# A change to a kernel

A Trainium2 kernel in raw Bass. Each change is traced through the code before it is run; then its result is given, and at the end why.

## The inputs

From the reference program:

~~~python
kernel_name = 'mk_decoder_postln_d1_seqx_r4_8e2ea2'
~~~

The reference program's inputs, by name, type and shape:

~~~text
x: float32 [32, 256, 256]
ctx_1024: float32 [32, 77, 256]
L0_attn_w_qkv: float32 [256, 768]
L0_attn_b_qkv: float32 [768]
L0_attn_w_proj: float32 [256, 256]
L0_attn_b_proj: float32 [256]
L0_xattn_w_q: float32 [256, 1024]
L0_xattn_w_k: float32 [256, 1024]
L0_xattn_w_v: float32 [256, 1024]
L0_xattn_w_o: float32 [1024, 256]
L0_ffn_k0: bool [512, 1024]
L0_ffn_k1: bool [1024, 1024]
L0_ffn_k2: bool [1024, 256]
L0_ffn_s0: float32 []
L0_ffn_s1: float32 []
L0_ffn_s2: float32 []
~~~

## The kernel

This version passes the check below. Parts that the changes do not touch are left out, as marked.

~~~python
from contextlib import ExitStack
import concourse.bass as bass
from concourse import mybir
F32 = mybir.dt.float32
F32R = mybir.dt.float32r
F16 = mybir.dt.float16
BF16 = mybir.dt.bfloat16
U8 = mybir.dt.uint8
ALU = mybir.AluOpType
ACT = mybir.ActivationFunctionType
AX_X = mybir.AxisListType.X
P = 128
# ... lines 13 to 15 left out
def nth(i, per, k):
    return i * per + k
def decoder_layer(nc, x, ctx, w_qkv, b_qkv, w_proj, b_proj, w_q, w_k, w_v, w_o, k0, k1, k2, s0, s1, s2, out):
    B, S, D = x.shape
    SK = ctx.shape[1]
    H = 16
    HD = D // H
    XD = w_q.shape[1] // H
    F = k1.shape[0]
    KD = D // P
    TB = S // P
    NP = H // 2
    KX = w_q.shape[1] // P
    KF = F // P
# ... lines 30 to 32 left out
    ROW_M = 3 * HD
    KST = ROW_M + 1
    NQ = D // HD // 2
    with ExitStack() as stack:
        def sb(name, shape, dt):
            return stack.enter_context(nc.sbuf_tensor(name, shape, dt))
        def sem(name):
            return stack.enter_context(nc.semaphore(name))
        wqkv_h = sb("wqkv_h", [P, KD, 3 * D], F32R)
        wqkv_l = sb("wqkv_l", [P, KD, 3 * D], F32R)
# ... lines 43 to 46 left out
        wk = sb("wk", [P, KD, H * XD], F32)
        wv = sb("wv", [P, KD, H * XD], F32)
        wo_h = sb("wo_h", [P, KX, D], F32R)
        wo_l = sb("wo_l", [P, KX, D], F32R)
        w0 = sb("w0", [P, KD, F], F16)
        w1 = sb("w1", [P, KF, F], F16)
# ... lines 53 to 56 left out
        ident = sb("ident", [P, P], F32)
# ... lines 58 to 65 left out
        x_in = sb("x_in", [P, TB, D], F32)
        xb = sb("xb", [P, TB, D], F32)
        xt_h = sb("xt_h", [P, KD, S], F32R)
        xt_l = sb("xt_l", [P, KD, S], F32R)
        low = sb("low", [P, KX, S], F32R)
        q2_l = low
        high = sb("high", [P, KX, S], F32R)
# ... lines 73 to 79 left out
        qk_h = probs_flat[:, 0:4 * S].bitcast(F32R).rearrange("p (m t) -> p m t", m=4)
        qk_l = probs_flat[:, 4 * S:8 * S].bitcast(F32R).rearrange("p (m t) -> p m t", m=4)
        o_h = sb("o_h", [P, KD, S], F32R)
        o_l = sb("o_l", [P, KD, S], F32R)
        x1 = sb("x1", [P, TB, D], F32)
        c_in = sb("c_in", [SK, D], F32)
        ct = sb("ct", [P, KD, SK + 1], F32)
# ... lines 87 to 90 left out
        o_raw = o2[:, 0:4, :]
# ... lines 92 to 94 left out
        x2 = sb("x2", [P, TB, D], F32)
        x2t_h = sb("x2t_h", [P, KD, S], F16)
        x2t_l = sb("x2t_l", [P, KD, S], F16)
        r0_h = sb("r0_h", [P, KF, S], F16)
        r0_l = sb("r0_l", [P, KF, S], F16)
        r1_h = sb("r1_h", [P, KF, S], F16)
        r1_l = sb("r1_l", [P, KF, S], F16)
# ... lines 102 to 104 left out
        row_max2 = sb("row_max2", [P, TB, P], F32)
        inv_s = row_max2[:].rearrange("p b h -> p (b h)")
        head_rows = sb("head_rows", [P, S], F32R)
        neg_max = head_rows[0:H, :]
        neg_max2 = head_rows
        inv_h = head_rows
        stats = sb("stats", [P, 3, TB, 6], F32)
        mv = sb("mv", [P, 3, TB, 2], F32)
        var_eps = sb("var_eps", [P, 3, TB], F32)
        rstd = sb("rstd", [P, 3, TB], F32)
        ps = stack.enter_context(nc.psum_tensor("ps", [P, 8, 512], F32))
        w_in = [sem(f"w_in{n}") for n in range(4)]
        wkv_in = sem("wkv_in")
        kb_in = sem("kb_in")
        small_in = sem("small_in")
        x_loaded = sem("x_loaded")
        c_loaded = sem("c_loaded")
# ... lines 122 to 128 stand in the diff
        w_high = sem("w_high")
        w_low = sem("w_low")
        w_bin = sem("w_bin")
        coef = sem("coef")
        pe_xt, pe_qk, pe_v, pe_x2t, pe_ct, pe_k2, pe_v2 = (sem("pe_" + n) for n in "xt qk v x2t ct k2 v2".split())
        pe_sq, pe_mt, pe_st, pe_pv, pe_pj, pe_x1t = (sem("pe_" + n) for n in "sq mt st pv pj x1t".split())
        pe_q2, pe_sq2, pe_mt2, pe_st2, pe_pv2, pe_iv, pe_wo = (
            sem("pe_" + n) for n in "q2 sq2 mt2 st2 pv2 iv wo".split())
        pe_z0, pe_z1, pe_z2 = (sem("pe_" + n) for n in "z0 z1 z2".split())
        a_xt, a_qk, a_x2t, a_ct, a_k2, a_v2, a_nm, a_p, a_o, a_oh, a_x1t, a_q2, a_nm2, a_p2, a_o2, a_ih, a_o2h, a_r0, a_r1 = (
            sem("a_" + n) for n in "xt qk x2t ct k2 v2 nm p o oh x1t q2 nm2 p2 o2 ih o2h r0 r1".split())
        d_xt, d_qk, d_v, d_x2t, d_k2, d_v2, d_mx, d_rc, d_on, d_ol, d_y1, d_x1, d_x1t, d_q2, d_mx2, d_is, d_il = (
            sem("d_" + n) for n in "xt qk v x2t k2 v2 mx rc on ol y1 x1 x1t q2 mx2 is il".split())
        d_o2, d_o2l, d_y2, d_x2, d_r0, d_r1, d_y3, d_out = (
            sem("d_" + n) for n in "o2 o2l y2 x2 r0 r1 y3 out".split())
        d_bn = [sem(f"d_bn{n}") for n in range(3)]
        d_ag = [sem(f"d_ag{n}") for n in range(3)]
        g_xb, g_p = sem("g_xb"), sem("g_p")
        passed_dve, passed_pool = sem("passed_dve"), sem("passed_pool")
        g_ve = [sem(f"g_ve{n}") for n in range(3)]
        g_rs = [sem(f"g_rs{n}") for n in range(3)]
# ... lines 150 to 152 left out
        def column_pieces(n, stage, dst):
            if n:
                return [(stage, dst[:])]
            pieces = [(stage[:, :, 2 * D:], dst[:, :, 2 * D:])]
            for kk in range(KD):
                for m in range(2 * KD):
                    src = stage[:, kk, (m // 2) * D:(m // 2 + 1) * D].rearrange("p (n e d) -> p e d n", e=2, d=HD)
# ... lines 160 to 167 stand in the diff
        kb1 = probs[:].rearrange("p a b -> p (a b)").bitcast(U8).rearrange("p (k n) -> p k n", k=KF)
        o2_flat = o2[:].rearrange("p a b -> p (a b)")
        stage_qkv = o2_flat[:, 0:KD * 3 * D].rearrange("p (k n) -> p k n", k=KD)
        stage_p = o2_flat[:, KD * 3 * D:].rearrange("p (k n) -> p k n", k=KD)
        stage_q = o2_flat.rearrange("p (k n) -> p k n", k=KD)
        stage_o = probs_flat.rearrange("p (k n) -> p k n", k=KX)
        split = ((stage_qkv, wqkv_h, wqkv_l), (stage_p, wp_h, wp_l), (stage_q, wq_h, wq_l), (stage_o, wo_h, wo_l))
        @block.sync
        def _(sp):
            sp.dma_start(x_in[:], x[0].rearrange("(b p) d -> p b d", p=P)).then_inc(x_loaded, 16)
            sp.dma_start(c_in[:], ctx[0]).then_inc(c_loaded, 16)
            sp.dma_start(stage_qkv, w_qkv.rearrange("(k p) n -> p k n", p=P)).then_inc(w_in[0], 16)
            sp.dma_start(stage_p, w_proj.rearrange("(k p) n -> p k n", p=P)).then_inc(w_in[1], 16)
            for m in range(2 * KD):
                src = b_qkv[(m // 2) * D:(m // 2 + 1) * D].rearrange("(p e d) -> e d p", e=2, d=HD)[m % 2]
                sp.dma_start(bias_qk[:, m:m + 1], src, allow_slow_non_contiguous=True).then_inc(small_in, 16)
            for b in range(TB):
                sp.dma_start(bias_v[:, b, :], b_qkv[2 * D:3 * D].partition_broadcast(P)).then_inc(small_in, 16)
# ... lines 186 to 191 left out
            sp.dma_start(wk[:], w_k.rearrange("(k p) n -> p k n", p=P)).then_inc(wkv_in, 16)
# ... lines 193 to 198 left out
            def load(j):
                sp.wait_ge(pe_xt, nth(j, 1, 0))
                sp.wait_ge(g_xb, nth(j, 1, 0))
                sp.wait_ge(pe_ct, nth(j, 1, 0))
                sp.dma_start(x_in[:], x_rows[bass.ds(j * S, S), :].rearrange("(b p) d -> p b d", p=P))\
                  .then_inc(x_loaded, 16)
                sp.dma_start(c_in[:], ctx_rows[bass.ds(j * SK, SK), :]).then_inc(c_loaded, 16)
            def head_stacks(j):
                sp.wait_ge(a_qk, nth(j, 4, 4))
                sp.dma_start(qk_d[0], qk_h.bitcast(F32)).then_inc(qk_saved, 16)
                sp.wait_ge(d_qk, nth(j, 4, 4))
                sp.dma_start(qk_d[1], qk_l.bitcast(F32)).then_inc(qk_saved, 16)
                sp.wait_ge(qk_saved, nth(j, 32, 32))
                for dst, at, both, one, done in ((q_st, 0, HD, 0, q_stacked), (k_st, KD, 0, 2 * HD, k_stacked)):
                    for e in range(2):
                        src = qk_d[:, :, at + e, :].rearrange("a (d p) t -> (a d) p t", p=NP)
                        r = 64 * e + both
                        sp.dma_start(dst[r:r + 2 * HD, :, :].bitcast(F32), src).then_inc(done, 16)
                        r = 64 * e + one
                        sp.dma_start(dst[r:r + HD, :, :].bitcast(F32), src[0:HD]).then_inc(done, 16)
            def attention(i, first, f, more=True):
                if more:
                    load(i + 1)
                sp.wait_ge(a_nm, nth(i, 1, 1))
                sp.wait_ge(q_stacked, nth(i, 64, 64))
                for e in range(2):
                    sp.dma_start(q_st[64 * e + ROW_M:64 * e + ROW_M + 1, :, :].bitcast(F32),
# ... lines 226 to 236 stand in the diff
                    head_stacks(i + 1)
            def store(f):
                sp.wait_ge(d_out, nth(f, 2, 2))
# ... lines 240 to 243 left out
            with sp.Fori(1, B - 1) as i:
                attention(i, False, i - 1)
            attention(B - 1, False, B - 2, more=False)
            store(B - 1)
            sp.wait_ge(stored, 16 * B)
        @block.gpsimd
        def _(pool):
            pool.memset(ident[:], 0.0).then_inc(const_pool, 1)
# ... lines 252 to 260 left out
            pool.affine_select(out=head_row[:], in_=head_row[:], compare_op=ALU.is_equal, fill=0.0, base=0,
                               pattern=[[-1, 4], [-32, 4], [0, SK + 1]], channel_multiplier=1).then_inc(const_pool, 1)
# ... lines 263 to 270 left out
            def biased(j):
                pool.wait_ge(x_loaded, nth(j, 16, 16))
                pool.tensor_tensor(xb[:], x_in[:], bias_p[:], ALU.add).then_inc(g_xb, 1)
            def attention(i, first, f, more=True):
                for n in range(NP):
                    pool.wait_ge(a_p, nth(i, NP, n + 1))
# ... lines 277 to 286 left out
            def inverse_deviation(n, i):
                pool.wait_ge(d_ag[n], nth(i, 2, 2))
                pool.sem_inc(passed_pool, 1)
                pool.tensor_scalar(var_eps[:, n, :], mv[:, n, :, 1], EPS, None, ALU.add).then_inc(g_ve[n], 1)
# ... lines 291 to 294 left out
            with pool.Fori(1, B - 1) as i:
                attention(i, False, i - 1)
            attention(B - 1, False, B - 2, more=False)
            inverse_deviation(2, B - 1)
        @block.scalar
        def _(act):
            for n, (stage, high_part, _) in enumerate(split):
                act.wait_ge(w_in[n], 16)
                pieces = column_pieces(n, stage, high_part)
                for src, dst in pieces:
# ... lines 305 to 341 stand in the diff
                        act.wait_ge(pe_pv, nth(i, NP, n - 1))
                    b = 4 + 2 * (n % 2)
                    act.activation(pr[:, n % 2, :, :], ps[:, b:b + 2, P:512], ACT.Exp, scale=SELF_SCALE)\
                       .then_inc(a_p, 1)
                    if n in (5, NP - 1):
                        m = n // 6
                        act.wait_ge(pe_pv, nth(i, NP, 4 * m + 4))
                        act.activation(o_raw[:, 2 * m:2 * m + 2, :], ps[:, 2 + m, :], ACT.Copy).then_inc(a_o, 1)
# ... lines 350 to 356 stand in the diff
                act.activation(o_h[:, 1, :], o_c[:, 1, :], ACT.Copy).then_inc(a_oh, 1)
                act.wait_ge(pe_x1t, nth(i, 1, 1))
                act.activation(xt_h[:], ps[:, 6, :], ACT.Copy).then_inc(a_x1t, 1)
                for u in range(4):
                    act.wait_ge(pe_q2, nth(i, 4, u + 1))
                    act.activation(q2_h[:, 2 * u:2 * u + 2, :], ps[:, 6 + u % 2, :], ACT.Copy).then_inc(a_q2, 1)
                act.wait_ge(pe_mt2, nth(i, 1, 1))
                act.activation(neg_max2[:], ps[:, 2, 0:S], ACT.Copy, scale=-1.0).then_inc(a_nm2, 1)
                if more:
                    transposed_x(i + 1)
                for u in range(5):
                    if u < 4:
                        for e in range(2):
                            act.wait_ge(pe_st2, nth(i, 8, 2 * u + e + 1))
                            if u >= 2:
# ... lines 372 to 382 stand in the diff
                    queries_keys(i + 1, 1)
                for u in range(4):
                    act.wait_ge(d_o2, nth(i, 4, u + 1))
                    act.activation(high[:, 2 * u:2 * u + 2, :], o2[:, 2 * u:2 * u + 2, :], ACT.Copy)\
                       .then_inc(a_o2h, 1)
            def transposed_x2(f):
                act.wait_ge(pe_x2t, nth(f, 1, 1))
                act.activation(x2t_h[:], ps[:, 3, :], ACT.Copy).then_inc(a_x2t, 1)
            transposed_x(0)
            queries_keys(0, 0)
            queries_keys(0, 1)
            attention(0, True, None)
            with act.Fori(1, B - 1) as i:
                attention(i, False, i - 1)
# ... lines 397 to 405 stand in the diff
            dve.memset(v[:], 1.0).then_inc(const_dve, 1)
            dve.memset(kbd_h[:].bitcast(F32), 0.0).then_inc(const_dve, 1)
            dve.memset(row_max2[:], 0.0).then_inc(const_dve, 1)
# ... lines 409 to 431 left out
            dve.tensor_tensor(w0[:], kb0[:, 0:KD, :], kb0[:, KD:2 * KD, :], ALU.subtract).then_inc(w_bin, 1)
            dve.tensor_scalar(w1[:], kb1, ffn_coef[:, 1:2], ffn_coef[:, 2:3], ALU.mult, ALU.add).then_inc(w_bin, 1)
            dve.tensor_scalar(w2[:], kb2, 2.0, -1.0, ALU.mult, ALU.add).then_inc(w_bin, 1)
            dve.wait_ge(w_bin, 1)
            dve.tensor_scalar(w0[:], w0[:], ffn_coef[:, 0:1], None, ALU.mult).then_inc(w_bin, 1)
# ... lines 437 to 441 left out
            def layer_norm_stats(n, y, i):
                for b in range(TB):
                    dve.bn_stats(stats[:, n, b, :], y[:, b, :]).then_inc(d_bn[n], 1)
                for b in range(TB):
                    dve.wait_ge(d_bn[n], nth(i, 2, b + 1))
                    dve.sem_inc(passed_dve, 1)
                    dve.bn_aggr(mv[:, n, b, :], stats[:, n, b, :]).then_inc(d_ag[n], 1)
            def layer_norm_apply(n, dst, y, done, i):
                dve.wait_ge(g_rs[n], nth(i, 1, 1))
# ... lines 451 to 459 stand in the diff
                bank = 4 + h % 4
                for b, keys in enumerate((slice(0, P), slice(S, 2 * S))):
                    k = 2 * h + b
                    width = (b + 1) * P
                    if not (isinstance(i, int) and i == 0 and k < 4):
                        dve.wait_ge(d_mx, nth(i, 2 * H, k - 3))
                    dve.sem_inc(passed_dve, 1)
                    dve.tensor_tensor_reduce(out=junk[:, h % 2, b * P:b * P + width], in0=ps[:, bank, keys],
                                             in1=causal[:, b * P:b * P + width], scale=1.0, scalar=LOWEST,
                                             op0=ALU.add, op1=ALU.max, accum_out=row_max[:, b, h:h + 1])\
                       .then_inc(d_mx, 1)
            def transposed_x(j):
                dve.wait_ge(a_xt, nth(j, 1, 1))
                dve.tensor_tensor(xt_l[:].rearrange("p a b -> p (a b)"), ps[:, 3, :],
# ... lines 474 to 489 stand in the diff
            def self_output_low(i, m):
                dve.wait_ge(a_oh, nth(i, 2, m + 1))
                dve.tensor_tensor(o_l[:, m, :], o_c[:, m, :], o_h[:, m, :].bitcast(F32), ALU.subtract).then_inc(d_ol, 1)
            def attention(i, first, f, first_f=False, more=True):
                for n in range(2):
                    for e in range(2):
# ... lines 496 to 521 stand in the diff
                dve.tensor_copy(v2[:, 512:1024], ps[0:SK, 7, :]).then_inc(d_v2, 1)
                dve.wait_ge(pe_pj, nth(i, 1, 1))
                dve.tensor_tensor(x1[:].rearrange("p a b -> p (a b)"), ps[:, 4, :],
                                  xb[:].rearrange("p a b -> p (a b)"), ALU.add).then_inc(d_y1, 1)
                dve.wait_ge(d_y1, nth(i, 1, 1))
                layer_norm_stats(0, x1, i)
                layer_norm_apply(0, x1, x1, d_x1, i)
                dve.wait_ge(a_x1t, nth(i, 1, 1))
                dve.tensor_tensor(xt_l[:].rearrange("p a b -> p (a b)"), ps[:, 6, :],
                                  xt_h[:].rearrange("p a b -> p (a b)").bitcast(F32), ALU.subtract).then_inc(d_x1t, 1)
                for u in range(5):
                    if u < 4:
                        dve.wait_ge(a_q2, nth(i, 4, u + 1))
                        dve.tensor_tensor(q2_l[:, 2 * u:2 * u + 2, :].rearrange("p a b -> p (a b)"), ps[:, 6 + u % 2, :],
                                          q2_h[:, 2 * u:2 * u + 2, :].rearrange("p a b -> p (a b)").bitcast(F32),
                                          ALU.subtract).then_inc(d_q2, 1)
                    if u >= 1:
                        for t in (2 * u - 2, 2 * u - 1):
                            dve.wait_ge(pe_sq2, nth(i, KX, t + 1))
                            at = 64 * (t % 2) + t // 2
                            dve.tensor_reduce(row_max2[:, :, at:at + 33:32],
                                              ps[:, 4 + t % 2, :].rearrange("p (b e k) -> p b e k", b=2, e=2)[:, :, :, 0:SK],
                                              AX_X, ALU.max).then_inc(d_mx2, 1)
                if more:
                    transposed_x(i + 1)
                if not first:
                    ffn_sum(f, first_f)
# ... lines 549 to 553 left out
                if more:
                    queries_keys(i + 1, 0)
                    queries_keys(i + 1, 1)
                for u in range(5):
# ... lines 558 to 562 left out
                    if u < 2 and more:
                        queries_keys(i + 1, u + 2)
                    if u >= 1:
                        dve.wait_ge(a_o2h, nth(i, 4, u))
                        dve.tensor_tensor(low[:, 2 * u - 2:2 * u, :], o2[:, 2 * u - 2:2 * u, :],
                                          high[:, 2 * u - 2:2 * u, :].bitcast(F32), ALU.subtract).then_inc(d_o2l, 1)
# ... lines 569 to 575 stand in the diff
                layer_norm_apply(1, x2, x2, d_x2, i)
            def transposed_x2(f):
                dve.wait_ge(a_x2t, nth(f, 1, 1))
                dve.tensor_tensor(x2t_l[:].rearrange("p a b -> p (a b)"), ps[:, 3, :],
                                  x2t_h[:].rearrange("p a b -> p (a b)"), ALU.subtract).then_inc(d_x2t, 1)
            def ffn_sum(f, first_f):
                if not first_f:
                    dve.wait_ge(stored, nth(f, 16, 0))
                for b in range(TB):
                    dve.wait_ge(pe_z2, nth(f, 2, b + 1))
                    dve.scalar_tensor_tensor(y3[:, b, :], ps[:, b, 0:D], ffn_coef[:, 3:4], x2[:, b, :],
                                             ALU.mult, ALU.add).then_inc(d_y3, 1)
                dve.wait_ge(d_y3, nth(f, 2, 2))
# ... lines 589 to 592 left out
            for m in range(4):
                queries_keys(0, m)
            self_values(0)
            attention(0, True, None)
            attention(1, False, 0, first_f=True)
            with dve.Fori(2, B - 1) as i:
                attention(i, False, i - 1)
# ... lines 600 to 608 stand in the diff
        def _(pe):
            pe.wait_ge(const_pool, 14)
# ... lines 611 to 614 left out
            def transposes(src, bank, i, done):
                for kk in range(KD):
                    for b in range(TB):
# ... lines 618 to 626 stand in the diff
            def tokens_by_weights(dst, a_h, a_l, b, w_h, w_l, cols, blocks):
                rows = slice(b * P, (b + 1) * P)
                for kk in range(blocks):
                    for n, (a, w) in enumerate(((a_h, w_h), (a_l, w_h), (a_h, w_l))):
# ... lines 631 to 662 stand in the diff
                    pe.wait_ge(d_r1, nth(f, 4, 4))
                rows = slice(b * P, (b + 1) * P)
                for kk in range(KF):
                    pe.matmul(ps[:, b, 0:D], r1_h[:, kk, rows], w2[:, kk, :], start=kk == 0, stop=False)
                    last = pe.matmul(ps[:, b, 0:D], r1_l[:, kk, rows], w2[:, kk, :], start=False, stop=kk == KF - 1)
                last.then_inc(pe_z2, 1)
            def transposed_x2(f):
                pe.wait_ge(d_x2, nth(f, 2, 2))
                transposes(x2, 3, f, pe_x2t)
            def scores_by_query(i, h):
                if h >= 4:
                    pe.wait_ge(d_mx, nth(i, 2 * H, 2 * (h - 3)))
                rows = slice(64 * (h % 2), 64 * (h % 2) + ROW_M)
                for b in range(TB):
                    last = pe.matmul(ps[:, 4 + h % 4, b * S:(b + 1) * S], q_st[rows, h // 2, b * P:(b + 1) * P],
                                     k_st[rows, h // 2, :], start=True, stop=True)
                last.then_inc(pe_sq, 1)
            def scores_by_key(i, n):
                if n >= 2:
                    pe.wait_ge(a_p, nth(i, NP, n - 1))
                for e in range(2):
                    rows = slice(64 * e, 64 * e + KST)
# ... lines 685 to 688 left out
            def values(i, n):
                pe.wait_ge(g_p, nth(i, NP, n + 1))
                for e in range(2):
# ... lines 692 to 694 left out
                    rows = slice(32 * j, 32 * j + 32)
# ... lines 696 to 700 left out
            def cross_scores_by_query(i, t):
                if t >= 2:
                    pe.wait_ge(d_mx2, nth(i, KX, t - 1))
# ... lines 704 to 707 left out
            def cross_scores_by_key(i, u):
                if u >= 2:
                    pe.wait_ge(a_p2, nth(i, 8, 2 * u - 2))
                for e in range(2):
                    rows = slice(64 * e, 64 * e + 64)
                    for t in (2 * u, 2 * u + 1):
                        dst = ps[0:SK, 4 + 2 * (u % 2) + e, (t % 2) * S:(t % 2 + 1) * S]
                        pe.matmul(dst, kbd_h[:, t, e, 0:SK], q2_h[:, t, :], start=True, stop=False)
                        pe.matmul(dst, kbd_h[:, t, e, 0:SK], q2_l[:, t, :], start=False, stop=False)
                        pe.matmul(dst, k2_l[rows, t, 0:SK], q2_h[rows, t, :], start=False, stop=False)
                        last = pe.matmul(dst, head_row[:, t // 2, 2 * (t % 2) + e, 0:SK], neg_max2[:],
                                         start=False, stop=True)
                    last.then_inc(pe_st2, 1)
            def cross_values(i, u):
# ... lines 722 to 724 left out
                for t in (2 * u, 2 * u + 1):
                    for e in range(2):
                        p = probs[0:SK, 2 * (u % 2) + e, (t % 2) * S:(t % 2 + 1) * S]
                        pe.matmul(ps[64 * e:64 * e + 64, 2, (t % 2) * S:(t % 2 + 1) * S],
                                  v2[:, (2 * t + e) * XD:(2 * t + e + 1) * XD], p, start=True, stop=True)
                for t in (2 * u, 2 * u + 1):
                    for e in range(2):
                        p = probs[0:SK, 2 * (u % 2) + e, (t % 2) * S:(t % 2 + 1) * S]
                        j = (2 * t + e) % 4
# ... lines 734 to 750 stand in the diff
                if u >= 2:
                    pe.wait_ge(d_o2, nth(i, 4, u - 1))
                for t in (2 * u, 2 * u + 1):
                    dst = ps[:, 2 + u % 2, (t % 2) * S:(t % 2 + 1) * S]
                    seam = (2 * t + 1) * (SK + 1)
                    pair = head_row[:].rearrange("p u j k -> p (u j k)")[:, seam - XD:seam + XD]
# ... lines 757 to 804 stand in the diff
                                         start=kk == 0, stop=kk == KD - 1)
                    last.then_inc(pe_v2, 1)
                pe.wait_ge(a_oh, nth(i, 2, 2))
                pe.wait_ge(d_ol, nth(i, 2, 2))
                for b in range(TB):
                    last = tokens_by_weights(ps[:, 4, b * D:(b + 1) * D], o_h, o_l, b, wp_h, wp_l, slice(0, D), KD)
# ... lines 811 to 821 stand in the diff
                    if u < 4:
                        if u >= 2:
# ... lines 824 to 853 stand in the diff
                spread_inverse(i, 0)
                spread_inverse(i, 1)
                if more:
# ... lines 857 to 875 stand in the diff
            with pe.Fori(2, B - 1) as i:
                attention(i, False, i - 1)
# ... lines 878 to 886 stand in the diff
        "L0_xattn_w_k", "L0_xattn_w_v", "L0_xattn_w_o", "L0_ffn_k0", "L0_ffn_k1", "L0_ffn_k2", "L0_ffn_s0",
        "L0_ffn_s1", "L0_ffn_s2"]
def kernel(**inputs):
# ... lines 890 to 895 left out
    for name in _INS:
        a = _np.ascontiguousarray(inputs[name])
        arrays[f"in_{name}"] = a
        args.append(nc.dram_tensor(f"in_{name}", a.shape, _mybir.dt.from_np(a.dtype), kind="ExternalInput").ap())
    shape = tuple(inputs["x"].shape)
    args.append(nc.dram_tensor("out_0", shape, _mybir.dt.float32, kind="ExternalOutput").ap())
# ... lines 902 to 904 left out
~~~

## The check

Each version is built for the chip and then run in the instruction-level simulator with its race detector on. The run must end, and the outputs must be finite and agree with the reference within bounds. A version can fail by a data race, a semaphore race, a deadlock, NaN or inf, wrong values, a read of memory that it has not written, or a refusal by the build. The simulator fills memory that was never written with NaN and refuses most reads of bytes that still belong to an earlier tile. The race detector takes semaphore waits and drains, with what follows from them, as order. Queue order serves between TensorE's matmuls and transposes, except in the row-tile case below; on another engine it does not order a compute instruction's write after an earlier compute instruction's read, whatever the distance. It also counts as data races, when nothing orders them, two engines on one PSUM bank and 32-partition quadrant, reads included; two matmuls from different row tiles of one tiling mode into one bank and quadrant; and two Pool instructions in which different Q7 cores both read or both write the same 16 partitions, the cores being counted from each operand's start partition. A wait on an engine's compute instruction covers its earlier compute instructions. Most reads of SBUF or PSUM bytes last written under another tensor's name are refused, padding included.

## Change 1, to the kernel above

~~~diff
--- before.py
+++ after.py
@@ -122,7 +122,7 @@
         q_stacked = sem("q_stacked")
         k_stacked = sem("k_stacked")
         max_stacked = sem("max_stacked")
-        o_packed = sem("o_packed")
+        o_packed = [sem(f"o_packed{m}") for m in range(KD)]
         stored = sem("stored")
         const_pool = sem("const_pool")
         const_dve = sem("const_dve")
@@ -160,8 +160,7 @@
                     pieces.append((src[:, m % 2], dst[:, kk, m * P:(m + 1) * P].rearrange("p (d n) -> p d n", n=NP)))
             return pieces
         qk_d = nc.dram_tensor("qk_scratch", [2, P, 2 * KD, S], F32, kind="Internal").ap()
-        o_d = nc.dram_tensor("o_scratch", [KD, 2, P, S], F32, kind="Internal").ap()
-        qk_saved, o_saved = sem("qk_saved"), sem("o_saved")
+        qk_saved = sem("qk_saved")
         block = stack.enter_context(nc.Block())
         kb0 = r0_h[:].rearrange("p a b -> p (a b)").bitcast(U8).rearrange("p (k n) -> p k n", k=2 * KD)
         kb2 = r0_l[:].rearrange("p a b -> p (a b)").bitcast(U8)[:, 0:KF * D].rearrange("p (k n) -> p k n", k=KF)
@@ -226,11 +225,10 @@
                                  neg_max[e::2, :].bitcast(F32)).then_inc(max_stacked, 16)
                 for m in range(KD):
                     sp.wait_ge(a_o, nth(i, 2, m + 1))
-                    sp.dma_start(o_d[m].rearrange("e p t -> p e t"), o_raw[:, 2 * m:2 * m + 2, :]).then_inc(o_saved, 16)
-                    sp.wait_ge(o_saved, nth(i, 32, 16 * m + 16))
-                    rows = o_d[m].rearrange("e (r two) t -> two (e r) t", two=2)
                     for part, dst in ((1, s_c), (0, o_c)):
-                        sp.dma_start(dst[:, m, :], rows[part]).then_inc(o_packed, 16)
+                        for e in range(2):
+                            sp.dma_start(dst[64 * e:64 * e + 64, m, :], o_raw[part::2, 2 * m + e, :])\
+                              .then_inc(o_packed[m], 16)
                 if not first:
                     store(f)
                 if more:
@@ -305,37 +303,37 @@
                     last = act.activation(dst, src, ACT.Copy)
                 last.then_inc(w_high, 1)
             act.wait_ge(small_in, 16 * 11)
-            def relu(z, r_h, pe_z, done, low_done, f, u):
+            def relu(bank, r_h, pe_z, done, f, u):
                 act.wait_ge(pe_z, nth(f, 4, u + 1))
-                act.activation(r_h[:, 2 * u:2 * u + 2, :], ps[:, u % 2, :], ACT.Relu).then_inc(done, 1)
+                act.activation(r_h[:, 2 * u:2 * u + 2, :], ps[:, bank, :], ACT.Relu).then_inc(done, 1)
             def transposed_x(j):
                 act.wait_ge(pe_xt, nth(j, 1, 1))
                 act.activation(xt_h[:], ps[:, 3, :], ACT.Copy).then_inc(a_xt, 1)
+                act.wait_ge(pe_ct, nth(j, 1, 1))
+                act.activation(ct[:, :, 0:SK], ps[:, 2, 2 * P:].rearrange("p (k t) -> p k t", k=2)[:, :, 0:SK],
+                               ACT.Copy).then_inc(a_ct, 1)
             def queries_keys(j, u):
                 act.wait_ge(pe_qk, nth(j, 2, u + 1))
                 for m in (2 * u, 2 * u + 1):
-                    act.activation(qk_h[:, m, :], ps[:, 6 + u, (m % 2) * S:(m % 2 + 1) * S], ACT.Identity,
+                    act.activation(qk_h[:, m, :], ps[:, 4 + u, (m % 2) * S:(m % 2 + 1) * S], ACT.Identity,
                                    bias=bias_qk[:, m:m + 1]).then_inc(a_qk, 1)
             def attention(i, first, f, more=True):
-                act.wait_ge(pe_ct, nth(i, 1, 1))
-                act.activation(ct[:, :, 0:SK], ps[:, 2, 0:2 * P].rearrange("p (k t) -> p k t", k=2)[:, :, 0:SK],
-                               ACT.Copy).then_inc(a_ct, 1)
                 for n in range(2):
                     act.wait_ge(pe_k2, nth(i, 2, n + 1))
-                    src = ps[:, 6 + n, :].rearrange("p (m t) -> p m t", m=4)
+                    src = ps[:, 4 + n, :].rearrange("p (m t) -> p m t", m=4)
                     for e in range(2):
                         act.activation(kbd_h[64 * e:64 * e + 64, 4 * n:4 * n + 4, e, 0:SK],
                                        src[64 * e:64 * e + 64, :, 0:SK], ACT.Copy).then_inc(a_k2, 1)
                 if not first:
                     transposed_x2(f)
                     for u in range(4):
-                        relu(ps, r0_h, pe_z0, a_r0, d_r0, f, u)
-                    relu(ps, r1_h, pe_z1, a_r1, d_r1, f, 0)
-                    relu(ps, r1_h, pe_z1, a_r1, d_r1, f, 1)
+                        relu(u, r0_h, pe_z0, a_r0, f, u)
+                    relu(0, r1_h, pe_z1, a_r1, f, 0)
+                    relu(1, r1_h, pe_z1, a_r1, f, 1)
                 act.wait_ge(pe_mt, nth(i, 1, 1))
                 act.activation(neg_max[:], ps[0:H, 2, 0:S], ACT.Copy, scale=-1.0).then_inc(a_nm, 1)
                 if not first:
-                    relu(ps, r1_h, pe_z1, a_r1, d_r1, f, 2)
+                    relu(0, r1_h, pe_z1, a_r1, f, 2)
                 for n in range(NP):
                     act.wait_ge(pe_st, nth(i, NP, n + 1))
                     if n >= 2:
@@ -350,7 +348,7 @@
                 act.wait_ge(d_on, nth(i, 2, 1))
                 act.activation(o_h[:, 0, :], o_c[:, 0, :], ACT.Copy).then_inc(a_oh, 1)
                 if not first:
-                    relu(ps, r1_h, pe_z1, a_r1, d_r1, f, 3)
+                    relu(1, r1_h, pe_z1, a_r1, f, 3)
                 act.wait_ge(pe_v2, nth(i, 2, 1))
                 act.activation(v2[:, 0:512], ps[0:SK, 5, :], ACT.Copy).then_inc(a_v2, 1)
                 act.wait_ge(d_on, nth(i, 2, 2))
@@ -372,11 +370,11 @@
                                 act.wait_ge(pe_pv2, nth(i, 4, u - 1))
                             act.activation(probs[0:SK, 2 * (u % 2) + e, :], ps[0:SK, 4 + 2 * (u % 2) + e, :],
                                            ACT.Exp, scale=CROSS_SCALE).then_inc(a_p2, 1)
+                    if u == 4 and more:
+                        queries_keys(i + 1, 0)
                     if u >= 1:
                         act.wait_ge(pe_pv2, nth(i, 4, u))
                         act.activation(o2[:, 2 * u - 2:2 * u, :], ps[:, 2, :], ACT.Copy).then_inc(a_o2, 1)
-                if more:
-                    queries_keys(i + 1, 0)
                 act.wait_ge(d_is, nth(i, 1, 1))
                 act.activation(inv_h[:], inv_s, ACT.Copy).then_inc(a_ih, 1)
                 if more:
@@ -397,9 +395,9 @@
             attention(B - 1, False, B - 2, more=False)
             transposed_x2(B - 1)
             for u in range(4):
-                relu(ps, r0_h, pe_z0, a_r0, d_r0, B - 1, u)
+                relu(u, r0_h, pe_z0, a_r0, B - 1, u)
             for u in range(4):
-                relu(ps, r1_h, pe_z1, a_r1, d_r1, B - 1, u)
+                relu(u % 2, r1_h, pe_z1, a_r1, B - 1, u)
         @block.vector
         def _(dve):
             dve.memset(k_st[:].bitcast(F32), 1.0).then_inc(const_dve, 1)
@@ -451,9 +449,9 @@
                 for b in range(TB):
                     dve.tensor_scalar(dst[:, b, :], y[:, b, :], mv[:, n, b, 0:1], rstd[:, n, b:b + 1],
                                       ALU.subtract, ALU.mult).then_inc(done, 1)
-            def relu_low(r_h, r_l, high_done, done, f, u):
+            def relu_low(bank, r_h, r_l, high_done, done, f, u):
                 dve.wait_ge(high_done, nth(f, 4, u + 1))
-                dve.scalar_tensor_tensor(r_l[:, 2 * u:2 * u + 2, :], ps[:, u % 2, :].rearrange("p (a t) -> p a t", a=2),
+                dve.scalar_tensor_tensor(r_l[:, 2 * u:2 * u + 2, :], ps[:, bank, :].rearrange("p (a t) -> p a t", a=2),
                                          0.0, r_h[:, 2 * u:2 * u + 2, :], ALU.max, ALU.subtract).then_inc(done, 1)
             def self_max(i, h):
                 dve.wait_ge(pe_sq, nth(i, H, h + 1))
@@ -474,16 +472,16 @@
                                   xt_h[:].rearrange("p a b -> p (a b)").bitcast(F32), ALU.subtract).then_inc(d_xt, 1)
             def queries_keys(j, m):
                 dve.wait_ge(a_qk, nth(j, 4, 2 * (m // 2) + 2))
-                dve.scalar_tensor_tensor(qk_l[:, m, :], ps[:, 6 + m // 2, (m % 2) * S:(m % 2 + 1) * S],
+                dve.scalar_tensor_tensor(qk_l[:, m, :], ps[:, 4 + m // 2, (m % 2) * S:(m % 2 + 1) * S],
                                          bias_qk[:, m:m + 1], qk_h[:, m, :].bitcast(F32),
                                          ALU.add, ALU.subtract).then_inc(d_qk, 1)
             def self_values(j):
                 dve.wait_ge(pe_v, nth(j, 1, 1))
                 dve.tensor_tensor(v[:, :, :, 0::2].rearrange("p b h d -> p (b h) d"),
-                                  ps[:, 5, :].rearrange("p (m d) -> p m d", d=HD),
+                                  ps[:, 6, :].rearrange("p (m d) -> p m d", d=HD),
                                   bias_v[:].rearrange("p b (h d) -> p (b h) d", d=HD), ALU.add).then_inc(d_v, 1)
             def self_output(i, m):
-                dve.wait_ge(o_packed, nth(i, 64, 32 * m + 32))
+                dve.wait_ge(o_packed[m], nth(i, 64, 64))
                 dve.reciprocal(s_c[:, m, :], s_c[:, m, :]).then_inc(d_rc, 1)
                 dve.wait_ge(d_rc, nth(i, 2, m + 1))
                 dve.tensor_tensor(o_c[:, m, :], o_c[:, m, :], s_c[:, m, :], ALU.mult).then_inc(d_on, 1)
@@ -496,26 +494,26 @@
                         dve.wait_ge(a_k2, nth(i, 4, 2 * n + e + 1))
                         rows = slice(64 * e, 64 * e + 64)
                         dve.tensor_tensor(k2_l[rows, 4 * n:4 * n + 4, 0:SK],
-                                          ps[:, 6 + n, :].rearrange("p (m t) -> p m t", m=4)[rows, :, 0:SK],
+                                          ps[:, 4 + n, :].rearrange("p (m t) -> p m t", m=4)[rows, :, 0:SK],
                                           kbd_h[rows, 4 * n:4 * n + 4, e, 0:SK].bitcast(F32), ALU.subtract)\
                            .then_inc(d_k2, 1)
                 if not first:
                     transposed_x2(f)
                     for u in range(4):
-                        relu_low(r0_h, r0_l, a_r0, d_r0, f, u)
+                        relu_low(u, r0_h, r0_l, a_r0, d_r0, f, u)
                 for h in range(10):
                     self_max(i, h)
                 if not first:
-                    relu_low(r1_h, r1_l, a_r1, d_r1, f, 0)
+                    relu_low(0, r1_h, r1_l, a_r1, d_r1, f, 0)
                 for h in range(10, H):
                     self_max(i, h)
                 if not first:
-                    relu_low(r1_h, r1_l, a_r1, d_r1, f, 1)
-                    relu_low(r1_h, r1_l, a_r1, d_r1, f, 2)
+                    relu_low(1, r1_h, r1_l, a_r1, d_r1, f, 1)
+                    relu_low(0, r1_h, r1_l, a_r1, d_r1, f, 2)
                 self_output(i, 0)
                 self_output_low(i, 0)
                 if not first:
-                    relu_low(r1_h, r1_l, a_r1, d_r1, f, 3)
+                    relu_low(1, r1_h, r1_l, a_r1, d_r1, f, 3)
                 self_output(i, 1)
                 self_output_low(i, 1)
                 dve.wait_ge(pe_v2, nth(i, 2, 2))
@@ -569,7 +567,7 @@
                 if more:
                     self_values(i + 1)
                 dve.wait_ge(pe_wo, nth(i, 1, 1))
-                dve.tensor_tensor(x2[:].rearrange("p a b -> p (a b)"), ps[:, 4, :],
+                dve.tensor_tensor(x2[:].rearrange("p a b -> p (a b)"), ps[:, 7, :],
                                   x1[:].rearrange("p a b -> p (a b)"), ALU.add).then_inc(d_y2, 1)
                 dve.wait_ge(d_y2, nth(i, 1, 1))
                 layer_norm_stats(1, x2, i)
@@ -600,9 +598,9 @@
             attention(B - 1, False, B - 2, more=False)
             transposed_x2(B - 1)
             for u in range(4):
-                relu_low(r0_h, r0_l, a_r0, d_r0, B - 1, u)
+                relu_low(u, r0_h, r0_l, a_r0, d_r0, B - 1, u)
             for u in range(4):
-                relu_low(r1_h, r1_l, a_r1, d_r1, B - 1, u)
+                relu_low(u % 2, r1_h, r1_l, a_r1, d_r1, B - 1, u)
             ffn_sum(B - 1, False)
             ffn_norm(B - 1)
         @block.tensor
@@ -618,9 +616,11 @@
                         last = pe.transpose(ps[:, bank, kk * S + b * P:kk * S + (b + 1) * P],
                                             src[:, b, kk * P:(kk + 1) * P], ident[:])
                 last.then_inc(done, 1)
-            def weights_by_tokens(dst, w_h, w_l, cols, a_h, a_l):
-                for kk in range(KD):
-                    for n, (w, a) in enumerate(((w_h, a_h), (w_h, a_l), (w_l, a_h))):
+            def weights_by_tokens(dst, w_h, w_l, cols, a_h, a_l, low_ready=None):
+                for n, (w, a) in enumerate(((w_h, a_h), (w_l, a_h), (w_h, a_l))):
+                    if n == 2 and low_ready:
+                        pe.wait_ge(*low_ready)
+                    for kk in range(KD):
                         last = pe.matmul(dst, w[:, kk, cols], a[:, kk, :], start=kk == 0 and n == 0,
                                          stop=kk == KD - 1 and n == 2)
                 return last
@@ -631,32 +631,31 @@
                         last = pe.matmul(dst, a[:, kk, rows], w[:, kk, cols], start=kk == 0 and n == 0,
                                          stop=kk == blocks - 1 and n == 2)
                 return last
-            def hidden(f, w, blocks, a_h, a_l, m):
-                for kk in range(blocks):
-                    pe.matmul(ps[:, (m // 2) % 2, (m % 2) * S:(m % 2 + 1) * S], w[:, kk, m * P:(m + 1) * P],
-                              a_h[:, kk, :], start=kk == 0, stop=False)
-                    last = pe.matmul(ps[:, (m // 2) % 2, (m % 2) * S:(m % 2 + 1) * S], w[:, kk, m * P:(m + 1) * P],
-                                     a_l[:, kk, :], start=False, stop=kk == blocks - 1)
-                return last
-            def layer0(f, u, first_f):
+            def layer0(f, u):
                 if u == 0:
                     pe.wait_ge(a_x2t, nth(f, 1, 1))
-                    pe.wait_ge(d_x2t, nth(f, 1, 1))
-                if u < 2:
-                    if not first_f:
-                        pe.wait_ge(d_y3, nth(f, 2, u - 1))
-                else:
-                    pe.wait_ge(d_r0, nth(f, 4, u - 1))
-                hidden(f, w0, KD, x2t_h, x2t_l, 2 * u)
-                hidden(f, w0, KD, x2t_h, x2t_l, 2 * u + 1).then_inc(pe_z0, 1)
-            def layer1(f, m):
+                for half, x2t in enumerate((x2t_h, x2t_l)):
+                    if u == 0 and half == 1:
+                        pe.wait_ge(d_x2t, nth(f, 1, 1))
+                    if u == 3 and half == 0:
+                        pe.wait_ge(d_x2t, nth(f, 1, 1))
+                    for m in (2 * u, 2 * u + 1):
+                        for kk in range(KD):
+                            last = pe.matmul(ps[:, u, (m % 2) * S:(m % 2 + 1) * S], w0[:, kk, m * P:(m + 1) * P],
+                                             x2t[:, kk, :], start=half == 0 and kk == 0, stop=half == 1 and kk == KD - 1)
+                last.then_inc(pe_z0, 1)
+            def layer1(f, q):
+                m, part = q // 4, q % 4
                 u = m // 2
-                if m == 0:
+                if q == 0:
                     pe.wait_ge(d_r0, nth(f, 4, 4))
-                if m % 2 == 0 and u >= 2:
+                if q % 8 == 0 and u >= 2:
                     pe.wait_ge(d_r1, nth(f, 4, u - 1))
-                last = hidden(f, w1, KF, r0_h, r0_l, m)
-                if m % 2:
+                for kk in (2 * part, 2 * part + 1):
+                    dst = ps[:, u % 2, (m % 2) * S:(m % 2 + 1) * S]
+                    pe.matmul(dst, w1[:, kk, m * P:(m + 1) * P], r0_h[:, kk, :], start=kk == 0, stop=False)
+                    last = pe.matmul(dst, w1[:, kk, m * P:(m + 1) * P], r0_l[:, kk, :], start=False, stop=kk == KF - 1)
+                if q % 8 == 7:
                     last.then_inc(pe_z1, 1)
             def layer2(f, b):
                 if b == 0:
@@ -734,17 +733,23 @@
                         last = pe.matmul(ps[32 * j:32 * j + 32, 3, 0:S], sum_col[:, u, :], p,
                                          start=u == 0, stop=u == 3)
                 last.then_inc(pe_pv2, 1)
-            def queries_keys(j):
-                pe.wait_ge(a_xt, nth(j, 1, 1))
-                pe.wait_ge(d_xt, nth(j, 1, 1))
-                for m in range(4):
-                    last = weights_by_tokens(ps[:, 6 + m // 2, (m % 2) * S:(m % 2 + 1) * S], wqkv_h, wqkv_l,
+            def transposed_inputs(j):
+                pe.wait_ge(x_loaded, nth(j, 16, 16))
+                transposes(x_in, 3, j, pe_xt)
+                pe.wait_ge(c_loaded, nth(j, 16, 16))
+                for kk in range(KD):
+                    last = pe.transpose(ps[:, 2, (2 + kk) * P:(2 + kk) * P + SK], c_in[:, kk * P:(kk + 1) * P],
+                                        ident[0:SK, 0:SK])
+                last.then_inc(pe_ct, 1)
+            def queries_keys(j, u):
+                for m in (2 * u, 2 * u + 1):
+                    last = weights_by_tokens(ps[:, 4 + m // 2, (m % 2) * S:(m % 2 + 1) * S], wqkv_h, wqkv_l,
                                              slice(m * P, (m + 1) * P), xt_h, xt_l)
                     if m % 2:
                         last.then_inc(pe_qk, 1)
             def self_values(j):
                 for b in range(TB):
-                    last = tokens_by_weights(ps[:, 5, b * D:(b + 1) * D], xt_h, xt_l, b, wqkv_h, wqkv_l,
+                    last = tokens_by_weights(ps[:, 6, b * D:(b + 1) * D], xt_h, xt_l, b, wqkv_h, wqkv_l,
                                              slice(2 * D, 3 * D), KD)
                 last.then_inc(pe_v, 1)
             def spread_inverse(i, u):
@@ -757,48 +762,46 @@
                     pe.matmul(dst, pair, inv_h[:], start=True, stop=False)
                     last = pe.matmul(dst, pair, inv_l[:], start=False, stop=True)
                 last.then_inc(pe_iv, 1)
+            LEAD = 0
             def attention(i, first, f, first_f=False, more=True):
-                pe.wait_ge(c_loaded, nth(i, 16, 16))
-                for kk in range(KD):
-                    last = pe.transpose(ps[:, 2, kk * P:kk * P + SK], c_in[:, kk * P:(kk + 1) * P], ident[0:SK, 0:SK])
-                last.then_inc(pe_ct, 1)
                 pe.wait_ge(a_ct, nth(i, 1, 1))
                 pe.wait_ge(d_qk, nth(i, 4, 4))
                 for m in range(KX):
                     for kk in range(KD):
-                        last = pe.matmul(ps[:, 6 + m // 4, (m % 4) * P:(m % 4) * P + SK], wk[:, kk, m * P:(m + 1) * P],
+                        last = pe.matmul(ps[:, 4 + m // 4, (m % 4) * P:(m % 4) * P + SK], wk[:, kk, m * P:(m + 1) * P],
                                          ct[:, kk, 0:SK], start=kk == 0, stop=kk == KD - 1)
                     if m % 4 == 3:
                         last.then_inc(pe_k2, 1)
                 if not first:
                     transposed_x2(f)
+                    if not first_f:
+                        pe.wait_ge(d_y3, nth(f, 2, 0))
                     for u in range(4):
-                        layer0(f, u, first_f)
+                        layer0(f, u)
                 pe.wait_ge(q_stacked, nth(i, 64, 64))
                 pe.wait_ge(k_stacked, nth(i, 64, 64))
+                pe.wait_ge(d_k2, nth(i, 4, 4))
                 pe.wait_ge(d_v, nth(i, 1, 1))
-                pe.wait_ge(d_k2, nth(i, 4, 4))
                 for h in range(H):
                     scores_by_query(i, h)
-                    if not first and h in (3, 6, 9, 12):
-                        layer1(f, h // 3 - 1)
+                    if not first and h >= LEAD:
+                        layer1(f, h - LEAD)
                 pe.wait_ge(d_mx, nth(i, 2 * H, 2 * H))
                 for b in range(TB):
                     last = pe.transpose(ps[0:H, 2, b * P:(b + 1) * P], row_max[:, b, :], ident[:])
                 last.then_inc(pe_mt, 1)
                 if not first:
-                    layer1(f, 4)
-                    layer1(f, 5)
+                    for q in range(H - LEAD, 24):
+                        layer1(f, q)
                 pe.wait_ge(max_stacked, nth(i, 32, 32))
                 pe.wait_ge(a_nm, nth(i, 1, 1))
                 for n in range(NP + 1):
                     if n < NP:
                         scores_by_key(i, n)
+                    if n < NP and not first:
+                        layer1(f, 24 + n)
                     if n >= 1:
                         values(i, n - 1)
-                if not first:
-                    layer1(f, 6)
-                    layer1(f, 7)
                 for n in range(2):
                     for kk in range(KD):
                         last = pe.matmul(ps[0:SK, 5 + 2 * n, :], ct[:, kk, 0:SK], wv[:, kk, n * 512:(n + 1) * 512],
@@ -811,11 +814,9 @@
                 last.then_inc(pe_pj, 1)
                 if not first:
                     layer2(f, 0)
-                    layer2(f, 1)
                 pe.wait_ge(d_x1, nth(i, 2, 2))
                 transposes(x1, 6, i, pe_x1t)
                 pe.wait_ge(a_x1t, nth(i, 1, 1))
-                pe.wait_ge(d_x1t, nth(i, 1, 1))
                 pe.wait_ge(a_v2, nth(i, 1, 1))
                 pe.wait_ge(d_v2, nth(i, 1, 1))
                 for u in range(5):
@@ -824,30 +825,35 @@
                             pe.wait_ge(d_q2, nth(i, 4, u - 1))
                         for t in (2 * u, 2 * u + 1):
                             last = weights_by_tokens(ps[:, 6 + u % 2, (t % 2) * S:(t % 2 + 1) * S], wq_h, wq_l,
-                                                     slice(t * P, (t + 1) * P), xt_h, xt_l)
+                                                     slice(t * P, (t + 1) * P), xt_h, xt_l,
+                                                     (d_x1t, nth(i, 1, 1)) if t == 0 else None)
                         last.then_inc(pe_q2, 1)
                     if u >= 1:
                         pe.wait_ge(a_q2, nth(i, 4, u))
                         cross_scores_by_query(i, 2 * u - 2)
                         cross_scores_by_query(i, 2 * u - 1)
+                if not first:
+                    layer2(f, 1)
                 pe.wait_ge(d_mx2, nth(i, KX, KX))
                 for b in range(TB):
                     last = pe.transpose(ps[:, 2, b * P:(b + 1) * P], row_max2[:, b, :], ident[:])
                 last.then_inc(pe_mt2, 1)
                 if more:
-                    pe.wait_ge(x_loaded, nth(i + 1, 16, 16))
-                    transposes(x_in, 3, i + 1, pe_xt)
+                    transposed_inputs(i + 1)
                 pe.wait_ge(a_nm2, nth(i, 1, 1))
                 pe.wait_ge(d_q2, nth(i, 4, 4))
                 for u in range(5):
                     if u < 4:
                         cross_scores_by_key(i, u)
                     if u == 1 and more:
+                        pe.wait_ge(a_ct, nth(i + 1, 1, 1))
                         pe.wait_ge(d_xt, nth(i + 1, 1, 1))
+                    if u == 4 and more:
+                        queries_keys(i + 1, 0)
                     if u >= 1:
                         cross_values(i, u - 1)
                 if more:
-                    queries_keys(i + 1)
+                    queries_keys(i + 1, 1)
                 pe.wait_ge(a_ih, nth(i, 1, 1))
                 pe.wait_ge(d_il, nth(i, 1, 1))
                 pe.wait_ge(a_o2, nth(i, 4, 4))
@@ -857,19 +863,21 @@
                     self_values(i + 1)
                 spread_inverse(i, 2)
                 spread_inverse(i, 3)
-                for b in range(TB):
-                    rows = slice(b * P, (b + 1) * P)
-                    for t in range(KX):
-                        if b == 0 and t % 2 == 0:
-                            pe.wait_ge(a_o2h, nth(i, 4, t // 2 + 1))
+                for t in range(KX):
+                    if t % 2 == 0:
+                        pe.wait_ge(a_o2h, nth(i, 4, t // 2 + 1))
+                    for n, (a, w) in enumerate(((high, wo_h), (high, wo_l), (low, wo_h))):
+                        if t % 2 == 0 and n == 2:
                             pe.wait_ge(d_o2l, nth(i, 4, t // 2 + 1))
-                        for n, (a, w) in enumerate(((high, wo_h), (low, wo_h), (high, wo_l))):
-                            last = pe.matmul(ps[:, 4, b * D:(b + 1) * D], a[:, t, rows], w[:, t, :],
+                        for b in range(TB):
+                            last = pe.matmul(ps[:, 7, b * D:(b + 1) * D], a[:, t, b * P:(b + 1) * P], w[:, t, :],
                                              start=t == 0 and n == 0, stop=t == KX - 1 and n == 2)
                 last.then_inc(pe_wo, 1)
-            pe.wait_ge(x_loaded, 16)
-            transposes(x_in, 3, 0, pe_xt)
-            queries_keys(0)
+            transposed_inputs(0)
+            pe.wait_ge(a_xt, 1)
+            pe.wait_ge(d_xt, 1)
+            queries_keys(0, 0)
+            queries_keys(0, 1)
             self_values(0)
             attention(0, True, None)
             attention(1, False, 0, first_f=True)
@@ -878,9 +886,9 @@
             attention(B - 1, False, B - 2, more=False)
             transposed_x2(B - 1)
             for u in range(4):
-                layer0(B - 1, u, False)
-            for m in range(KF):
-                layer1(B - 1, m)
+                layer0(B - 1, u)
+            for q in range(4 * KF):
+                layer1(B - 1, q)
             for b in range(TB):
                 layer2(B - 1, b)
 _INS = ["x", "ctx_1024", "L0_attn_w_qkv", "L0_attn_b_qkv", "L0_attn_w_proj", "L0_attn_b_proj", "L0_xattn_w_q",
~~~

### Trace

1. The diff, in order.
- Semaphores: `o_packed` becomes a list of KD = 2; `o_saved` and the DRAM scratch `o_d` go.
- Sync: four SBUF-to-SBUF DMAs per m from `o_raw[part::2, 2 * m + e, :]` into `s_c`/`o_c`, 64 partitions each, onto `o_packed[m]`.
- Scalar: `relu` takes a bank (layer 0 in banks 0-3); the `ct` copy moves into `transposed_x(j)` and reads bank 2 from column 256; q/k and `k2` reads move from banks 6, 7 to 4, 5; `queries_keys(i + 1, 0)` moves to u == 4.
- Vector: the same banks; values read from bank 6; x2 sum from bank 7; `self_output` waits 64 on `o_packed[m]`.
- Tensor: `weights_by_tokens` reordered; `layer0` loops half, m, kk; `layer1` in quarters q; new `transposed_inputs`; split `queries_keys`; self values to bank 6; `layer2(f, 1)` later; output projection to bank 7 with loops t, n, b.

2. Packing. For m = 0, `a_o` reaches 1 and four DMAs add 64 to `o_packed[0]`; the wait is `nth(i, 64, 64)` = 64(i+1). All four must land before it passes. Element check: old `"e (r two) t -> two (e r) t"` puts source row 2r+part of plane e at row 64e+r. New `o_raw[part::2, 2 * m + e, :]` into `dst[64 * e:64 * e + 64, m, :]` is the same map. The partition step is in dim 0, as in the kept `neg_max[e::2, :]`. Closed.

3. Banks 4 and 5 for the next q/k. In the last loop, u = 2 scores use banks 4, 5 and u = 3 use 6, 7. `queries_keys(i + 1, 0)` at u = 4 writes bank 4. Is the Exp of u = 2 done? `cross_values(i, 2)` has run at u = 3, but its opening lines 722 to 724 are left out, so whether it waits on `a_p2` there cannot be read. On bank 4 alone nothing is claimed.

4. Scalar/TensorE order at u = 4: scalar waits `pe_qk` before it waits `pe_pv2` 4; TensorE issues q/k block 0 before `cross_values(i, 3)`. No cycle: the u = 3 Exp precede both on scalar. Vector's q/k low parts follow `a_qk`. Then k2 into banks 4, 5 waits `d_qk` 4(i+1). Closed.

5. Scores banks. `scores_by_query` h = 0..3 write banks 4-7. Readers: k2 in 4, 5 closed by `pe.wait_ge(d_k2, nth(i, 4, 4))`; values in 6 closed by `d_v`; x2 in 7 closed for i ≥ 1 by `pe.wait_ge(d_x2, nth(f, 2, 2))` in `transposed_x2(f)`.

6. `layer1` counts with LEAD = 0. q = 0..15 run beside h = 0..15; q = 7 and 15 raise `pe_z1` to 4f+1 and 4f+2. Vector takes `relu_low` 0 after h = 9, and TensorE at h = 14 needs `self_max(10)`, behind that `relu_low`; q = 7 has been issued at h = 7, so it moves. q = 16 waits `d_r1` 4f+1, q = 24 waits 4f+2; vector supplies both after the sixteen maxima, without needing q = 24. Last trip q = 31 at n = 7. No deadlock. Within a bank, m completes before m+1 starts, so accumulation is safe. The overwrite of banks 0-3 is held by `pe.wait_ge(d_r0, nth(f, 4, 4))` at q = 0.

7. `layer0` accumulation. u = 0, bank 0, S = 256: half 0, m = 0: kk = 0 starts on columns 0-255, kk = 1 adds. Then m = 1, kk = 0 starts on columns 256-511. Then half 1, m = 0, start False on columns 0-255. Does the sum for m = 0 survive? The Trainium skill's PSUM page states that a starting matmul clears the written bits of the whole 2 KiB bank in the quadrants it writes, and that a later matmul without the flag overwrites where the bit is clear. So half 1 for m = 0 overwrites the high product with the `x2t_l` product. Every even m of layer 0 keeps only the low part. By the same page that is, on a chip, a wrong value with no error of its own.

8. Output projection: t = 0, n = 0 starts b = 0 on columns 0-255 of bank 7, then b = 1 on 256-511, clearing b = 0's bits. At n = 1, b = 0 overwrites: the `high`·`wo_h` term of t = 0 is lost for tokens 0-127. The same fault.

9. `transposed_inputs` in `attention(0)`, more True. TensorE sequence:
`last = pe.transpose(ps[:, 2, b * P:(b + 1) * P], row_max2[:, b, :], ident[:])`, `last.then_inc(pe_mt2, 1)`, then `transposed_inputs(i + 1)`: wait `x_loaded` 32, four transposes into bank 3, wait `c_loaded` 32, then `pe.transpose(ps[:, 2, (2 + kk) * P:(2 + kk) * P + SK], ...)` into bank 2, 128 partitions.
Scalar meanwhile: `act.wait_ge(pe_mt2, nth(i, 1, 1))`, then `act.activation(neg_max2[:], ps[:, 2, 0:S], ...)` reads bank 2 in all four quadrants and raises `a_nm2`.
Is the write ordered after that read? TensorE's `pe.wait_ge(a_nm2, nth(i, 1, 1))` comes after `transposed_inputs(i + 1)`. The body of `transposes` is printed and waits for nothing.

10. Could `c_loaded` carry the order? `load(1)` is issued at the start of sync's `attention(0)`, after `pe_xt` 1, `g_xb` 1 and `pe_ct` 1; none follows `a_nm2`. `x_loaded` is the same. Disjoint columns (0-255 against 256 up) do not help: the PSUM page has the collision by bank and quadrant, even with disjoint columns. Before the change, the ct transposes stood at the top of the next `attention`, far behind `a_nm2`. So TensorE writing bank 2 and ScalarE reading it have no order, on every trip with more True. The timing is close too: six transposes against one scalar read begun after `pe_mt2`.

11. Remaining places. `weights_by_tokens` with `low_ready` waits at n = 2 only for t = 0, and later t follow on the same queue. In `queries_keys`, `a_xt` precedes `a_ct` on scalar, so `a_ct` covers it; the prologue waits `a_xt` and `d_xt`. `layer2(f, 1)` writes bank 1, whose `relu_low` 3 is covered by the `d_r1` 4 wait (printed at the end of line group before `rows`). `ffn_sum` on vector follows the q2 loop, and TensorE reaches `layer2(f, 1)` without needing it. No further deadlock.

12. Weighing. Two accumulation faults (steps 7, 8) would corrupt values on a chip, seen only at the final comparison. The unordered bank 2 accesses (steps 9, 10) occur already in `attention(0)`, before its output projection and before any `layer0`, and rest on no schedule. The forecast is a data race: TensorE's context transposes against ScalarE's `neg_max2` read of PSUM bank 2.

Verdict before the run: it fails with a data race (chance of passing: 3 in 100).

### Result

The version failed with a data race.

~~~text
PsumBankConflict: PSUM bank conflict (core 0): PE WRITE(ps) and the earlier DVE READ(ps) both use PSUM bank 6, partitions 0-31, and nothing orders them: the earlier instruction is DVE instruction #117 and engine PE is only synchronized with DVE instructions through #116.
Prior Instruction I-1053 : DVE TensorTensor wait:S[a_x1t]>=1 out=[dt.float32r@xt_l_set:[[512, 128], [1, 512]]] in=[dt.float32@ps_set+3072:[[4096, 128], [1, 512]], dt.float32@xt_h_set:[[512, 128], [1, 512]]] op=AluOpType.subtract  update:S[d_x1t]++1
Current Instruction I-2328 :  PE Matmult wait:S[d_v2]>=1 out=[dt.float32@ps_set+3072:[[4096, 128], [1, 256]]] in=[dt.float32r@xt_h_set:[[512, 128], [1, 256]], dt.float32r@wq_h_set:[[2048, 128], [1, 128]]] start_tensor_calc=True stop_tensor_calc=False tile_size=(128, 128) tile_position=(0, 0) 
~~~

## Trying a fix

DVE instruction #117, the `xt_l` subtraction raising `d_x1t`, reads bank 6. TensorE's first q2 matmul, t = 0, writes `ps[:, 6 + u % 2, ...]`, again bank 6. Its waits cover DVE only through #116, because the change moved the `d_x1t` wait into `low_ready`, reached at n = 2. That placement guards the operand `xt_l`, not the bank. A repair can free bank 6 without losing the early high products: transposing x1 into bank 7 does it. `d_x1` follows DVE's `v2` read of bank 7, and q2 returns there at u = 1, behind the wait. The faults of steps 7 to 10 are mended too: one starting matmul per shared bank, and the `a_nm2` wait ahead of `transposed_inputs(i + 1)`.

~~~diff
--- before.py
+++ after.py
@@ -355,5 +355,5 @@
                 act.activation(o_h[:, 1, :], o_c[:, 1, :], ACT.Copy).then_inc(a_oh, 1)
                 act.wait_ge(pe_x1t, nth(i, 1, 1))
-                act.activation(xt_h[:], ps[:, 6, :], ACT.Copy).then_inc(a_x1t, 1)
+                act.activation(xt_h[:], ps[:, 7, :], ACT.Copy).then_inc(a_x1t, 1)
                 for u in range(4):
                     act.wait_ge(pe_q2, nth(i, 4, u + 1))
@@ -526,5 +526,5 @@
                 layer_norm_apply(0, x1, x1, d_x1, i)
                 dve.wait_ge(a_x1t, nth(i, 1, 1))
-                dve.tensor_tensor(xt_l[:].rearrange("p a b -> p (a b)"), ps[:, 6, :],
+                dve.tensor_tensor(xt_l[:].rearrange("p a b -> p (a b)"), ps[:, 7, :],
                                   xt_h[:].rearrange("p a b -> p (a b)").bitcast(F32), ALU.subtract).then_inc(d_x1t, 1)
                 for u in range(5):
@@ -643,5 +643,6 @@
                         for kk in range(KD):
                             last = pe.matmul(ps[:, u, (m % 2) * S:(m % 2 + 1) * S], w0[:, kk, m * P:(m + 1) * P],
-                                             x2t[:, kk, :], start=half == 0 and kk == 0, stop=half == 1 and kk == KD - 1)
+                                             x2t[:, kk, :], start=half == 0 and m == 2 * u and kk == 0,
+                                             stop=half == 1 and kk == KD - 1)
                 last.then_inc(pe_z0, 1)
             def layer1(f, q):
@@ -816,5 +817,5 @@
                     layer2(f, 0)
                 pe.wait_ge(d_x1, nth(i, 2, 2))
-                transposes(x1, 6, i, pe_x1t)
+                transposes(x1, 7, i, pe_x1t)
                 pe.wait_ge(a_x1t, nth(i, 1, 1))
                 pe.wait_ge(a_v2, nth(i, 1, 1))
@@ -839,7 +840,7 @@
                     last = pe.transpose(ps[:, 2, b * P:(b + 1) * P], row_max2[:, b, :], ident[:])
                 last.then_inc(pe_mt2, 1)
+                pe.wait_ge(a_nm2, nth(i, 1, 1))
                 if more:
                     transposed_inputs(i + 1)
-                pe.wait_ge(a_nm2, nth(i, 1, 1))
                 pe.wait_ge(d_q2, nth(i, 4, 4))
                 for u in range(5):
@@ -872,5 +873,5 @@
                         for b in range(TB):
                             last = pe.matmul(ps[:, 7, b * D:(b + 1) * D], a[:, t, b * P:(b + 1) * P], w[:, t, :],
-                                             start=t == 0 and n == 0, stop=t == KX - 1 and n == 2)
+                                             start=t == 0 and n == 0 and b == 0, stop=t == KX - 1 and n == 2)
                 last.then_inc(pe_wo, 1)
             transposed_inputs(0)
~~~

Bank 6 has no x1 reader left, and bank 7 is rewritten only after `a_x1t` and `d_x1t`. ScalarE raises `a_nm2` before `transposed_x(i + 1)`, so the earlier wait makes no cycle. In the shared banks the second half finds cleared bits and overwrites, then adds. The remaining risk is another fault hidden behind the first, most likely around banks 4 and 5 or the `probs` alias, where left-out waits decide. Passing is the likelier result. Chance of passing: 77 in 100.

The patched version stopped with an error in the simulator.

~~~text
RuntimeError: I-2637: start=False matmul into ps outside an open accumulation group in that PSUM bank (none started, already stopped, or the data belongs to another group): missing start=True?
~~~

### A second try, on top of the first

The run shows no bank 6 conflict any more, but the first patch fell short on the sums of steps 7 and 8. The message refuses a start=False matmul in a bank whose group is not open. I-2637 is not quoted with its operands; it is likely the output projection, which precedes any `layer0`. There b = 0 alone started, b = 1 never did, and at t = KX - 1, n = 2 the stop of b = 0 comes before the last matmul of b = 1. `layer0` has the same shape, with m in place of b. Two sums interleaved in one bank and the same quadrants need two starts, which clear each other, or share one group, which is refused. A repair must finish each sum before the next starts: b outermost, m outermost, with the low-part waits left after the first high products.

~~~diff
--- before.py
+++ after.py
@@ -635,13 +635,11 @@
                 if u == 0:
                     pe.wait_ge(a_x2t, nth(f, 1, 1))
-                for half, x2t in enumerate((x2t_h, x2t_l)):
-                    if u == 0 and half == 1:
-                        pe.wait_ge(d_x2t, nth(f, 1, 1))
-                    if u == 3 and half == 0:
-                        pe.wait_ge(d_x2t, nth(f, 1, 1))
-                    for m in (2 * u, 2 * u + 1):
+                for m in (2 * u, 2 * u + 1):
+                    for half, x2t in enumerate((x2t_h, x2t_l)):
+                        if m == 0 and half == 1:
+                            pe.wait_ge(d_x2t, nth(f, 1, 1))
                         for kk in range(KD):
                             last = pe.matmul(ps[:, u, (m % 2) * S:(m % 2 + 1) * S], w0[:, kk, m * P:(m + 1) * P],
-                                             x2t[:, kk, :], start=half == 0 and m == 2 * u and kk == 0,
+                                             x2t[:, kk, :], start=half == 0 and kk == 0,
                                              stop=half == 1 and kk == KD - 1)
                 last.then_inc(pe_z0, 1)
@@ -865,13 +863,13 @@
                 spread_inverse(i, 2)
                 spread_inverse(i, 3)
-                for t in range(KX):
-                    if t % 2 == 0:
-                        pe.wait_ge(a_o2h, nth(i, 4, t // 2 + 1))
-                    for n, (a, w) in enumerate(((high, wo_h), (high, wo_l), (low, wo_h))):
-                        if t % 2 == 0 and n == 2:
-                            pe.wait_ge(d_o2l, nth(i, 4, t // 2 + 1))
-                        for b in range(TB):
+                for b in range(TB):
+                    for t in range(KX):
+                        if b == 0 and t % 2 == 0:
+                            pe.wait_ge(a_o2h, nth(i, 4, t // 2 + 1))
+                        for n, (a, w) in enumerate(((high, wo_h), (high, wo_l), (low, wo_h))):
+                            if b == 0 and t % 2 == 0 and n == 2:
+                                pe.wait_ge(d_o2l, nth(i, 4, t // 2 + 1))
                             last = pe.matmul(ps[:, 7, b * D:(b + 1) * D], a[:, t, b * P:(b + 1) * P], w[:, t, :],
-                                             start=t == 0 and n == 0 and b == 0, stop=t == KX - 1 and n == 2)
+                                             start=t == 0 and n == 0, stop=t == KX - 1 and n == 2)
                 last.then_inc(pe_wo, 1)
             transposed_inputs(0)
~~~

Every sum of `layer0` and of the output projection now runs from its own start to its own stop before the next starts in that bank, so the refusal has no ground there and no partial sum of theirs loses its bits. The second start clears bits only of a finished sum, whose data stays. The waits fall on the first m and on b = 0; later matmuls follow in the queue, bank 3 of u = 3 included. What remains is a fault in later trips that no run has reached yet. Chance of passing: 83 in 100.

The patched version passed the check.

The pass confirms that bank 6 is free and that closed sums are accepted. The patched version was not run on a chip. It cures the race and gives up some overlap: `layer0` has only m = 0's high products before the `d_x2t` wait, the projection no longer alternates b, and the x transposes now wait for `a_nm2`. No run tested that hunk alone.

"A repair must finish each sum" is too strong, since separate banks would also do. "Share one group, which is refused" is too wide: the refused form had one start and two stops.

## Why change 1 failed

The deciding rule is in the message and in the Trainium skill's PSUM page: two engines may not use one bank and quadrant unordered. Before the change, `pe.wait_ge(d_x1t, nth(i, 1, 1))` stood ahead of the whole cross-query loop and gave that order. A chip would be harmed: the page gives `PSUM_COLLISION` and wrong data, and here the matmul can also overwrite columns 0-255 before the subtract has read them.

The second fault has two rules. By the same page, a start clears the written bits of its whole bank in the quadrants written, so two open sums there cannot both start. By the simulator's message, a matmul without a start needs an open group in its bank. Sums that run one after another meet both.

The trace in hindsight. The forecast of a data race was right, but for a wrong cause. Step 12 is false in naming "TensorE's context transposes against ScalarE's `neg_max2` read of PSUM bank 2" as the race met first: the reported pair lies in bank 6, earlier in `attention(0)`. Step 11 stated correctly that `low_ready` waits at n = 2 for t = 0, but did not ask who still reads bank 6 at n = 0.

The bank 2 race of steps 9 and 10 and the lost sums of steps 7 and 8 follow from the printed code and the PSUM page, but no run reported them. The refusal after the first try was of a form which that try had made, with one start for two sums, so it does not settle what the original loops would have given. Step 12's "seen only at the final comparison" is therefore not shown either. The patched version has none of the three. Step 6 is false in one clause: vector does not supply both `d_r1` counts after the sixteen maxima, since 4f+1 comes from the `relu_low` after h = 9, as the step itself says earlier; its conclusion of no deadlock stands. Step 3 stayed open on left-out lines.

To carry over. When a wait is moved later, to just before the first use of the operand it guards, check what else it ordered, above all whether the producer still reads the PSUM bank that the first, now earlier, matmuls overwrite.
